# A change to a kernel

A Trainium2 kernel in raw Bass. Each change is traced through the code before it is run; then its result is given, and at the end why.

## The inputs

From the reference program:

~~~python
kernel_name = 'mk_gnn_preln_d2_gnn_r64_61bb0b'
~~~

The reference program's inputs, by name, type and shape:

~~~text
x: float32 [10000, 512]
src: int32 [15000]
dst: int32 [15000]
L0_gnn_W_l: float32 [3, 512, 512]
L0_gnn_W_r: float32 [3, 512, 512]
L0_gnn_b: float32 [3, 512]
L0_gnn_ln_g: float32 [3, 512]
L0_gnn_ln_b: float32 [3, 512]
L1_gnn_Ws_self: float32 [3, 512, 512]
L1_gnn_Ws_neigh: float32 [3, 512, 512]
L1_gnn_bs: float32 [3, 512]
~~~

## The kernel

This version passes the check below. Parts that the changes do not touch are left out, as marked.

~~~python
import concourse.bass as bass
from concourse import mybir
from contextlib import ExitStack
F32 = mybir.dt.float32
F32R = mybir.dt.float32r
BF16 = mybir.dt.bfloat16
I32 = mybir.dt.int32
ALU = mybir.AluOpType
ACT = mybir.ActivationFunctionType
AX = mybir.AxisListType
ds = bass.ds
P = 128
LN_EPS = 1e-5
def build_gnn(nc, x, src, dst, W_l, W_r, b0, ln_g, ln_b, Ws_self, Ws_neigh, b1, out):
    N, D = x.shape
    E = src.shape[0]
    KC = D // P
    LA, LB = W_l.shape[0], Ws_self.shape[0]
    L = LA + LB
    QUAD = 4
# ... lines 21 to 25 left out
    EC = E // EP
    CB = max(b for b in range(1, 7) if EC % (2 * b) == 0)
# ... lines 28 to 41 left out
    H = [nc.dram_tensor(f"h{l}", (rows_of[l] + 1, D), F32, kind="Internal").ap() for l in range(L)]
    x1_dram = nc.dram_tensor("x1", (NP, D), F32, kind="Internal").ap()
    ctx = ExitStack()
    with ctx:
        def sb(name, shape, dt):
            return ctx.enter_context(nc.sbuf_tensor(name, shape, dt))
        def sem(name):
            return ctx.enter_context(nc.semaphore(name))
        banks = [ctx.enter_context(nc.psum_tensor(f"bank{i}", [P, 512], F32)) for i in range(8)]
        N_CONSTS = 12
        A_COUNT = 2
        A_MID = A_COUNT + 2
        ROWS = 4
        GROUPS = NQ // ROWS
        assert NQ % ROWS == 0 and 2 * A_COUNT == ROWS and 2 * A_MID == 2 * ROWS
        STEPS = EC // (2 * A_COUNT * CB)
        assert EC == 2 * A_COUNT * CB * STEPS and NQ == 4 + 4 * (NQ // 2 - A_MID - 2)
# ... lines 59 to 70 left out
        zero_row = sb("zero_row", [1, D], F32)
        eps = sb("eps", [P, 1], F32)
        rank1 = sb("rank1", [P, K], F32)
        bias = sb("bias", [P, L, D], F32)
        gain = sb("gain", [P, LA, D], F32)
        shift = sb("shift", [P, LA, D], F32)
        bsum = sb("bsum", [P, LA], F32)
        G = sb("G", [P, QUAD, D], F32)
# ... lines 79 to 82 left out
        wspare, wspare_r = two_views("wspare", [P, 2, KC, D])
        wsum = sb("wsum", [P, 2 * KC], F32)
        wneg = sb("wneg", [P, 2 * KC], F32)
        OUT = sb("OUT", [P, QUAD, D], F32)
        wraw, wraw_r = two_views("wraw", [P, 2, KC, D])
        W, Wr = two_views("W", [P, 4, KC, D])
# ... lines 89 to 98 left out
        Y = sb("Y", [P, QUAD, D], F32)
# ... lines 100 to 106 left out
        work = sb("work", [P, 5, D], F32)
        HB, T1, T2, SQ = work[:, 0:2, :], work[:, 2, :], work[:, 3, :], work[:, 4, :]
# ... lines 109 to 130 left out
        edge_id = edges_b[:, :, 3].bitcast(I32)
        edge_dw = edges_b[:, :, 1:3]
        unit_i = sb("unit_i", [1, 2, NT], I32)
        stage_c = sb("stage_c", [P, LG, 2], I32)
        X = sb("X", [P, QUAD, KC, P], F32)
        XR = sb("XR", [P, QUAD, D], F32)
        xhi = sb("xhi", [P, 2, KC, P], F32R)
        xlo = sb("xlo", [P, 2, KC, P], F32R)
        vhi = sb("vhi", [P, KC, P], F32R)
        vlo = sb("vlo", [P, KC, P], F32R)
        stat = sb("stat", [P, 2, 4], F32)
        mvb = sb("mvb", [P, 2, QUAD, 6], F32)
        mv = sb("mv", [P, 2, QUAD, 2], F32)
        ms = sb("ms", [P, 2, 3, QUAD], F32)
        ystat = sb("ystat", [P, QUAD, 6], F32)
        flat_x = X[:, :, :, :].rearrange("p q c k -> p (q c k)")
        flat_xr = XR[:, :, :].rearrange("p q d -> p (q d)")
        flat_y = Y[:, :, :].rearrange("p q d -> p (q d)")
        ctab = flat_xr[:, 0:4 * EK].rearrange("p (c t) -> p c t", t=4)
        c_i = flat_xr[:, 4 * EK:8 * EK].bitcast(I32).rearrange("p (k c) -> p k c", k=4)
        c_f = flat_xr[:, 8 * EK:16 * EK].rearrange("p (k c) -> p k c", k=8)
        bk_eq = flat_x[:, 0:QUAD * EK].rearrange("p (b c) -> p b c", b=QUAD)
        bk_cum = flat_x[:, QUAD * EK:2 * QUAD * EK].rearrange("p (b c) -> p b c", b=QUAD)
        ones_row = flat_x[:, 2 * QUAD * EK:3 * QUAD * EK]
        bk_sum = flat_x[:, 3 * QUAD * EK:3 * QUAD * EK + EK]
        put_i = flat_x[:, 3 * QUAD * EK + EK:3 * QUAD * EK + 2 * EK].bitcast(I32)
        looked = flat_x[:, 3 * QUAD * EK + 2 * EK:3 * QUAD * EK + 2 * EK + 32 * LG] \
            .rearrange("p (c e t) -> p c e t", c=LG, e=2)
# ... lines 159 to 164 stand in the diff
        gstage = sb("gstage", [P, QUAD], I32)
        mstage = sb("mstage", [P, QUAD], I32)
        V = sb("V", [P, D], F32)
        wcen = [T1, T2, SQ, V[:, :]]
        XG = sb("XG", [P, 2, D], F32)
        XS = sb("XS", [P, 2, P], F32)
        stage_i = sb("stage_i", [P, QUAD], I32)
        xstage_i = sb("xstage_i", [P, 2], I32)
        xstage_f = sb("xstage_f", [P, 4], F32)
        astage = sb("astage", [P, 2 * QUAD], I32)
        pads_set = sem("pads_set")
        edges_loaded = sem("edges_loaded")
        consts_made = sem("consts_made")
        consts_cast = sem("consts_cast")
        dve_chain = sem("dve_chain")
        next_built = sem("next_built")
        next_stored = sem("next_stored")
        zero_rows = sem("zero_rows")
        cnt_built = sem("cnt_built")
        cnt_used = sem("cnt_used")
        cnt_done = sem("cnt_done")
        cnt_link = sem("cnt_link")
        nodes_counted = sem("nodes_counted")
        nodes_based = sem("nodes_based")
        tab_built = sem("tab_built")
        tab_stored = sem("tab_stored")
        perm_link = sem("perm_link")
        perm_built = sem("perm_built")
# ... lines 193 to 204 left out
        pm_staged = sem("pm_staged")
        pm_loaded = sem("pm_loaded")
        pm_done = sem("pm_done")
        free_chain = sem("free_chain")
        look_staged = sem("look_staged")
        look_loaded = sem("look_loaded")
        look_done = sem("look_done")
        buck_link = sem("buck_link")
        buck_counted = sem("buck_counted")
        buck_based = sem("buck_based")
        buck2_link = sem("buck2_link")
        edge_zeroed = sem("edge_zeroed")
        edge_placed = sem("edge_placed")
        put_staged = sem("put_staged")
        put_stored = sem("put_stored")
        edges_back = sem("edges_back")
        tables_ready = sem("tables_ready")
        vecs_loaded = sem("vecs_loaded")
        wraw_loaded = sem("wraw_loaded")
        w_summed = sem("w_summed")
        w_turned = sem("w_turned")
        w_copied = sem("w_copied")
        w_mean = sem("w_mean")
        w_centred = sem("w_centred")
        w_high = sem("w_high")
        w_low = sem("w_low")
        quads_ready = sem("quads_ready")
# ... lines 232 to 237 stand in the diff
        a_stored = [sem(f"a_stored{b}") for b in range(ROWS)]
        x_staged = sem("x_staged")
        y_staged = sem("y_staged")
        y_loaded = [sem(f"y_loaded{j}") for j in range(QUAD)]
        x1_ready = sem("x1_ready")
        x1_stored = [sem(f"x1_stored{j}") for j in range(QUAD)]
        y_mean = sem("y_mean")
        y_squared = sem("y_squared")
        y_rstd = sem("y_rstd")
        y_std = sem("y_std")
        y_norm = sem("y_norm")
        x0_loaded = [sem(f"x0_loaded{j}") for j in range(QUAD)]
        x_loaded = [sem(f"x_loaded{j}") for j in range(QUAD)]
        x1_loaded = [sem(f"x1_loaded{j}") for j in range(QUAD)]
        out_stored = [sem(f"out_stored{j}") for j in range(QUAD)]
        xt_ready = sem("xt_ready")
        xhi_ready = sem("xhi_ready")
        xlo_ready = sem("xlo_ready")
        xr_ready = sem("xr_ready")
        h_ready = sem("h_ready")
        hb_ready = sem("hb_ready")
        sq_ready = sem("sq_ready")
        std_ready = sem("std_ready")
        rstd_ready = sem("rstd_ready")
        h_scaled = sem("h_scaled")
        h_shifted = sem("h_shifted")
        out_ready = sem("out_ready")
# ... lines 265 to 295 left out
        def wait_alone(eng, name, value):
            eng.wait_ge(name, value)
            eng.sem_inc(waits_passed[eng.engine.name], 1)
# ... lines 299 to 318 left out
        def heavy_quads(eng, qh, others):
            with eng.Fori(0, others) as h:
                yield within(qh + h, 0, NQ - 2), h
            yield NQ - 1, others
        def is_last(q):
            return isinstance(q, int) and q == NQ - 1
# ... lines 325 to 361 left out
        def _(sp):
            def load_rows(b, row):
                sp.dma_start(rows_in_place[b], x[ds(row, QUAD * P), :].rearrange("(p c) d -> p c d", c=QUAD)).then_inc(a_loaded[b], 16)
            def store_rows(s, b, row):
                wait_alone(sp, a_out, QUAD * (s + 1))
                sp.dma_start(H[0][ds(row, QUAD * P), :].rearrange("(p c) d -> p c d", c=QUAD), rows_in_place[b]).then_inc(a_stored[b], 16)
# ... lines 368 to 371 left out
            for b in range(ROWS):
# ... lines 373 to 383 left out
            for l in range(LA):
                sp.dma_start(bias[:, l, :], b0[l, :].partition_broadcast(P)).then_inc(vecs_loaded, 16)
                sp.dma_start(gain[:, l, :], ln_g[l, :].partition_broadcast(P)).then_inc(vecs_loaded, 16)
                sp.dma_start(shift[:, l, :], ln_b[l, :].partition_broadcast(P)).then_inc(vecs_loaded, 16)
            for l in range(LB):
                sp.dma_start(bias[:, LA + l, :], b1[l, :].partition_broadcast(P)).then_inc(vecs_loaded, 16)
            sp.wait_ge(consts_made, N_CONSTS)
            for l in range(L):
                sp.dma_start(H[l][rows_of[l]:rows_of[l] + 1, :], zero_row[:, :]).then_inc(zero_rows, 16)
                if l:
                    sp.dma_start(H[l][TOP - P:TOP, :].rearrange("p (a d) -> p a d", a=2),
                                 zeros[:, 0:D // 2].unsqueeze(1).broadcast_to([P, 2, D // 2])).then_inc(zero_rows, 16)
            store_rows(0, 0, 0)
            def store_and_load(g):
                for b in range(ROWS):
                    s = ROWS * g + b + 1
                    store_rows(s, (b + 1) % ROWS, QUAD * P * s)
                    wait_alone(sp, a_stored[b], 16 * g + 16)
                    load_rows(b, QUAD * P * (s + ROWS - 1) if not isinstance(g, int) or b < ROWS - 1 else N - QUAD * P)
            with sp.Fori(0, GROUPS - 2) as g:
                store_and_load(g)
            store_and_load(GROUPS - 2)
            for s in range(NQ - ROWS + 1, NQ - 1):
                store_rows(s, s % ROWS, QUAD * P * s)
            sp.wait_ge(a_stored[(NQ - 2) % ROWS], 16 * GROUPS)
            store_rows(NQ - 1, ROWS - 1, N - QUAD * P)
            def load_tile(l, q, j):
# ... lines 411 to 415 left out
                if (l - 1 if isinstance(q, int) and q == 0 else l) < LA:
# ... lines 417 to 437 left out
            for l in range(L):
# ... lines 439 to 448 left out
                def quad(q, loads=False):
                    for j in range(QUAD):
# ... lines 451 to 457 left out
                        elif j < QUAD - 1:
                            store(l, q - 1 if isinstance(q, int) else within(q - 1, 0, NQ - 3), j + 1)
                        else:
                            store(l, q, 0)
                if l < L - 1:
                    with sp.Fori(1, NQ - 3) as q:
# ... lines 464 to 470 left out
                else:
                    with sp.Fori(1, NQ - 2) as q:
# ... lines 473 to 491 left out
        def _(pool):
            nc.gpsimd.memset(src_w[:, :], 0).then_inc(pads_set, 1)
            nc.gpsimd.memset(dst_w[:, :], FAR).then_inc(pads_set, 1)
            nc.gpsimd.iota(diff_i[:, :], [[1, P]], 0, -1).then_inc(consts_made, 1)
            nc.gpsimd.iota(iota_i[:, :], [[1, CH]], 0, 0).then_inc(consts_made, 1)
            nc.gpsimd.iota(nid_i[:, :], [[1, NT]], 0, NT).then_inc(consts_made, 1)
            nc.gpsimd.memset(ones[:, :], 1.0).then_inc(consts_made, 1)
            nc.gpsimd.memset(zeros[:, :], 0.0).then_inc(consts_made, 1)
            nc.gpsimd.memset(eps[:, :], LN_EPS).then_inc(consts_made, 1)
            nc.gpsimd.memset(zero_row[:, :], 0.0).then_inc(consts_made, 1)
            nc.gpsimd.memset(unit_i[:, :, :], 0).then_inc(consts_made, 1)
            nc.gpsimd.memset(stage_c[:, :, :], 0).then_inc(consts_made, 1)
            nc.gpsimd.memset(ntab[:, :, :], 0.0).then_inc(consts_made, 1)
            nc.gpsimd.memset(pos_node_i[:, :], 0).then_inc(consts_made, 1)
            nc.gpsimd.memset(pos_read_i[:, :], 0).then_inc(consts_made, 1)
            assert N_CONSTS == 12
# ... lines 508 to 535 left out
            with pool.If(general > 0):
                pool.wait_ge(tab_stored, 16)
                pool.wait_ge(edges_loaded, 64)
                for b in range(ROWS):
                    pool.wait_ge(a_stored[b], 16 * GROUPS)
# ... lines 541 to 543 left out
                with pool.Fori(0, EK // LG) as g:
# ... lines 545 to 558 left out
                with pool.Fori(0, EK // LG) as g:
# ... lines 560 to 607 left out
            def look(q, h):
# ... lines 609 to 617 left out
                with pool.If(q < qm):
                    rounds, past = (rounds0, 0) if isinstance(h, int) else rounds_of(pool, q)
                    with pool.Fori(0, rounds) as k:
# ... lines 621 to 657 left out
            def later_neighbours(l, q, slots, past, rounds):
                with pool.If(rounds > 1):
                    with pool.Fori(1, rounds) as k:
# ... lines 661 to 669 left out
            def begin_at_once(l):
# ... lines 671 to 673 left out
                with pool.If(rounds0 > 0):
                    for j in range(QUAD):
                        second_neighbour(l, qh, 0, j, 0)
                    with pool.If(rounds0 > 1):
                        with pool.Fori(1, rounds0) as k:
# ... lines 679 to 685 left out
            def light_quads(l):
# ... lines 687 to 711 left out
                with pool.If(plain_quads > 0):
                    with pool.Fori(0, plain_quads) as q:
                        plain(within(q, 0, NQ - 1))
                with pool.If(qh >= LEAD):
# ... lines 716 to 720 left out
                    else:
                        with pool.Fori(0, 2) as h:
# ... lines 723 to 727 left out
                    with pool.If(rounds0 > 1):
                        with pool.Fori(1, rounds0) as k:
# ... lines 730 to 734 left out
                    with pool.If(rounds0 < K - 1):
                        with pool.Fori(0, K - 1 - rounds0) as k:
# ... lines 737 to 743 left out
            def gather_units(l, q, h, j):
                if j % 2:
                    return
                with pool.If(general > 0):
# ... lines 748 to 750 left out
                    with pool.Fori(0, within(units + units_too, 1, 2 * (E // UNIT + 1))) as k:
# ... lines 752 to 758 left out
                        for c in range(2):
                            pool.indirect_dma_start(
                                out=XG[:, c, :], out_offset=None, in_=H[l],
# ... lines 762 to 793 left out
            def scatter_out(q, j, later):
                n = QUAD * q + j
                if not isinstance(q, int):
# ... lines 797 to 818 left out
            def heavy_steps(l):
# ... lines 820 to 822 left out
                with pool.Fori(0, nh) as h:
# ... lines 824 to 862 left out
            for b in range(ROWS):
                pool.wait_ge(a_stored[b], 16 * GROUPS)
            pool.wait_ge(pos_ready, 1)
            for l in range(L):
# ... lines 867 to 877 left out
                else:
                    begin_at_once(l)
                    begun(l)
                    if l == 1:
                        with pool.Fori(1, nh) as h:
# ... lines 883 to 893 left out
        def _(pe):
# ... lines 895 to 898 left out
            with pe.Fori(0, EC // (2 * CB)) as i:
# ... lines 900 to 912 left out
            def permute():
                perm = banks[1][:, 0:NT]
                mm(perm, zeros[:, 0:P], zeros[:, 0:NT], start=True, stop=False, skip_group_check=True)
                with pe.Fori(0, NQ // 2) as i:
# ... lines 917 to 966 left out
            def sum_edges(l, q, h, j):
                with pe.If(general > 0):
# ... lines 969 to 974 left out
                    with pe.Fori(0, units) as k:
# ... lines 976 to 978 left out
                        for c in range(2):
                            last = mm(psV[:, :], XS[:, c, :], XG[:, c, :], start=False, stop=False, skip_group_check=True)
# ... lines 981 to 983 left out
            def turn_v(l, q, h, j):
                pe.wait_ge(v_ready, QUAD * (l * nh + h) + j + 1 + V_CREDIT)
                for c in range(KC):
                    last = nc.tensor.transpose(psVT[:, c * P:(c + 1) * P], V[:, c * P:(c + 1) * P], ident[:, :])
# ... lines 988 to 1027 left out
            for l in range(L):
                pe.wait_ge(w_low, 8 * l + KC)
                with pe.If(qh > 0):
                    with pe.Fori(0, qh) as q:
# ... lines 1032 to 1043 left out
        def _(act):
            def split_weights():
                for m in range(2):
                    for c in range(KC):
                        act.wait_ge(w_turned, KC * m + c + 1)
                        if m:
                            act.wait_ge(w_low, c + 1)
                        nc.scalar.activation(wcen[c], banks[4 + c][:, :], ACT.Copy,
                                             accum_out=wsum[:, c:c + 1]).then_inc(w_copied, 1)
                    for c in range(KC):
                        act.wait_ge(w_centred, KC * m + c + 1)
                        nc.scalar.copy(w_part(0, 2 * m)[:, c, :], wcen[c]).then_inc(w_high, 1)
            def copy_next_weights(l, first):
                for k in (first, first + 1):
                    act.wait_ge(w_turned, 8 * l + k + 1)
                    nc.scalar.activation(w_full(l, 1 - k // KC)[:, k % KC, :], banks[6 + k % 2][:, :], ACT.Copy,
                                         accum_out=wsum[:, k:k + 1]).then_inc(w_copied, 1)
            def high_next_weights(l, m, chunks):
                for c in chunks:
                    full = w_full(l, m)[:, c, :]
                    high = w_part(l, 2 * m)[:, c, :]
                    if l < LA:
                        k = KC * (1 - m) + c
                        act.wait_ge(w_mean, 2 + 3 * (l - 1) + (1 if m else 2 + c // 2))
                        nc.scalar.activation(high, full, ACT.Identity, bias=wneg[:, k:k + 1]).then_inc(w_high, 1)
                    else:
                        act.wait_ge(w_summed, l + 1)
                        nc.scalar.copy(high, full).then_inc(w_high, 1)
            act.wait_ge(edges_loaded, 64)
            for k in range(K):
# ... lines 1074 to 1093 stand in the diff
            act.sem_inc(out_ready, OUT_CREDIT)
            act.sem_inc(xr_ready, XR_CREDIT)
            act.sem_inc(y_std, LAG)
            act.sem_inc(y_squared, LAG)
            for j in range(QUAD):
                act.sem_inc(out_stored[j], 16)
            def split(l, q, j):
                n = (l * NQ + q) * QUAD + j
                act.wait_ge(xt_ready, n + 1)
                b = parity(l, q, j)
                act.wait_ge(h_ready, (n if ends(q, j) else n + 1) + H_CREDIT - 2)
                nc.scalar.copy(xhi[:, b, :, :].rearrange("p c k -> p (c k)"), psT[b][:, :]).then_inc(xhi_ready, count(q, j))
                if l < LA:
                    if l < LA - 1:
                        act.wait_ge(out_ready, n + 1)
                    else:
                        act.wait_ge(out_ready, l * NT + j + 1)
                        act.wait_ge(x1_ready, QUAD * q + j + 1)
                    nc.scalar.copy(XR[:, j, :], X[:, j, :, :].rearrange("p c k -> p (c k)")).then_inc(xr_ready, count(q, j))
                    if l == 0 and not is_last(q):
                        nc.scalar.copy(gstage[:, j:j + 1], pos_read_i[:, ds(QUAD * q + QUAD + j, 1)]).then_inc(x_staged, 1)
            def own_part(l, q, h, j):
                hn = QUAD * (l * nh + h) + j
                if l == 0 and j == 0:
                    wait_alone(act, tabs_done, h + 1)
                act.wait_ge(*x_in(l, q, j))
                wait_alone(act, v_ready, (hn if ends(q, j) else hn + 1) + V_CREDIT - T_CREDIT)
                nc.scalar.activation(T[:, parity(l, q, j), :], X[:, j, :, :].rearrange("p c k -> p (c k)"), ACT.Copy,
                                     scale=own_t[:, ds(QUAD * q + j, 1)]).then_inc(t_ready, count(q, j))
            def normalise_x1(l, q, j):
                act.wait_ge(y_norm, QUAD * q + j + 1 + LAG)
                act.wait_ge(out_stored[j], 16 * ((LA - 1) * turns(j) + q) + 16)
                nc.scalar.activation(OUT[:, j, :], Y[:, j, :], ACT.Relu, bias=ystat[:, j, 5:6],
                                     scale=ystat[:, j, 4:5]).then_inc(out_ready, count(q, j))
            def x1_root(l, q, j):
                act.wait_ge(y_mean, QUAD * q + j + 1 + LAG)
                nc.scalar.activation(SQ, Y[:, j, :], ACT.Square, bias=ystat[:, j, 1:2],
                                     accum_out=ystat[:, j, 2:3]).then_inc(y_squared, count(q, j))
                act.wait_ge(y_squared, QUAD * q + j + 1 + LAG)
                nc.scalar.activation(ystat[:, j, 3:4], ystat[:, j, 2:3], ACT.Sqrt,
                                     bias=eps[:, 0:1], scale=1.0 / D).then_inc(y_std, count(q, j))
            def back(l, q, j):
# ... lines 1136 to 1138 left out
                if l < LA:
                    nc.scalar.activation(SQ, HB[:, b, :], ACT.Square,
                                         accum_out=stat[:, b, 0:1]).then_inc(sq_ready, count(q, j))
                    act.wait_ge(sq_ready, n + 1)
                    nc.scalar.activation(stat[:, b, 1:2], stat[:, b, 0:1], ACT.Sqrt,
                                         bias=eps[:, 0:1], scale=1.0 / D).then_inc(std_ready, count(q, j))
# ... lines 1145 to 1156 left out
            def tile(l, q, j, h=None):
                weights_next = h is not None and is_last(q) and l < L - 1
                turned_next = weights_next and l + 1 < LA
                coming = following(l, q, j)
                if h is None:
# ... lines 1162 to 1177 left out
                if h is not None and coming:
# ... lines 1179 to 1191 left out
            for l in range(L):
                with act.If(qh > 0):
                    with act.Fori(0, qh) as q:
# ... lines 1195 to 1208 left out
        def _(dve):
# ... lines 1210 to 1219 left out
            dve.wait_ge(consts_made, N_CONSTS)
            v.tensor_copy(nid[:, :], nid_i[:, :])
            v.tensor_copy(iota_b[:, :], iota_i[:, 0:P])
            v.tensor_copy(iota[:, :], iota_i[:, :])
            link(v.tensor_copy(diff[:, :], diff_i[:, :]))
            v.tensor_scalar(ident[:, :], diff[:, :], 0.0, None, ALU.is_equal)
            v.tensor_scalar(rank1[:, :], iota[:, 0:K], 1.0, None, ALU.add)
            v.tensor_scalar(real[:, :], nid[:, :], float(N), None, ALU.is_lt)
            v.tensor_scalar(below[:, :], diff[:, :], 0.0, None, ALU.is_gt).then_inc(consts_cast, 1)
            sf, df, af, bf, ns_e, self_e, e1, e2, snf, dnf = (e_f[:, k, :] for k in range(10))
            dve.wait_ge(edges_loaded, 64)
            v.tensor_copy(sf, src_w[:, 0:EC])
            link(v.tensor_copy(df, dst_w[:, 0:EC]))
            link(v.tensor_scalar(e1, df, 1.0 / NT, 0.5 / NT - 0.5, ALU.mult, ALU.add))
            link(v.tensor_copy(e_i[:, :], e1))
            v.tensor_tensor(self_b[:, :], sf, df, ALU.is_equal)
            link(v.tensor_copy(af, e_i[:, :]))
            v.tensor_tensor(self_e, sf, df, ALU.is_equal)
            link(v.scalar_tensor_tensor(bf, af, -float(NT), df, ALU.mult, ALU.add))
            link(v.tensor_scalar(e1, bf, float(NT), None, ALU.is_ge))
            link(v.scalar_tensor_tensor(e1, bf, 0.0, e1, ALU.is_lt, ALU.subtract))
            v.tensor_tensor(da_b[:, :], af, e1, ALU.subtract)
            link(v.scalar_tensor_tensor(db_b[:, :], e1, float(NT), bf, ALU.mult, ALU.add))
            def count_step(i, b):
                if not isinstance(i, int) or i > 1:
                    dve.wait_ge(cnt_used, i - 1)
                cols = ds(i * CB, CB)
                v.tensor_tensor(oh_b[:, b, :, 0, :], bc_out(iota_b[0:EP, 0:NT], CB), bc_in(db_b[:, cols], NT),
                                ALU.is_equal).then_inc(cnt_link, 1)
                v.tensor_tensor(oh_a[:, b, :, :], bc_out(iota_b[0:EP, :], CB), bc_in(da_b[:, cols], P), ALU.is_equal)
# ... lines 1250 to 1280 stand in the diff
            link(v.tensor_copy(dnf, dst_w[:, 1:EC + 1]))
            v.tensor_tensor(e2, dnf, df, ALU.is_lt)
            link(v.tensor_tensor(e1, snf, dnf, ALU.is_equal))
            link(v.tensor_tensor(e1, self_e, e1, ALU.is_gt))
            link(v.tensor_tensor(snf, dnf, df, ALU.is_equal))
            link(v.tensor_tensor(e1, e1, snf, ALU.mult))
            link(v.tensor_tensor(e1, e1, e2, ALU.max))
            v.tensor_reduce(nsm[0:EP, 21:22], e1, AX.X, ALU.add)
            for i in range(1, A_COUNT):
# ... lines 1290 to 1300 stand in the diff
            v.tensor_scalar(two, ns, 1.5, None, ALU.is_ge)
            v.tensor_scalar(three, ns, 2.5, None, ALU.is_ge)
            link(v.scalar_tensor_tensor(heavy, ns, 0.5, t1, ALU.is_gt, ALU.max))
            link(v.tensor_tensor(heavy, heavy, real[:, :], ALU.mult))
            v.tensor_reduce(nsm[:, 22:23], ns, AX.X, ALU.max)
            v.tensor_tensor_scan(hcum, ones[:, 0:NT], heavy, 0.0, ALU.mult, ALU.add)
            v.tensor_tensor_scan(bcum, ones[:, 0:NT], two, 0.0, ALU.mult, ALU.add)
# ... lines 1308 to 1316 stand in the diff
            link(v.tensor_copy(nsm[:, 0:10], banks[3][:, 0:10]))
            link(v.tensor_scalar(nsm[:, 10:11], nsm[:, 4:5], -1.0, float(TOP), ALU.mult, ALU.add))
            v.tensor_tensor(nsm[:, 18:19], nsm[:, 10:11], nsm[:, 5:6], ALU.add)
            v.tensor_tensor(nsm[:, 11:12], nsm[:, 6:7], nsm[:, 5:6], ALU.subtract)
            v.tensor_scalar(nsm[:, 12:13], nsm[:, 6:7], -1.0, None, ALU.mult)
            v.tensor_tensor(nsm[:, 19:20], nsm[:, 10:11], nsm[:, 6:7], ALU.add)
            v.tensor_tensor(nsm[:, 13:14], nsm[:, 8:9], nsm[:, 9:10], ALU.add)
            v.scalar_tensor_tensor(hcum, hcum, nsm[:, 0:1], heavy, ALU.add, ALU.subtract)
            v.scalar_tensor_tensor(bcum, bcum, nsm[:, 1:2], two, ALU.add, ALU.subtract)
            link(v.scalar_tensor_tensor(ccum, ccum, nsm[:, 2:3], three, ALU.add, ALU.subtract))
            v.tensor_scalar(nsm[:, 14:15], nsm[:, 13:14], 0.5, None, ALU.is_lt)
            link(v.scalar_tensor_tensor(first, fcum, nsm[:, 3:4], cntf, ALU.add, ALU.subtract))
            v.tensor_scalar(first_i[:, :], first, float(E - 1), None, ALU.min).then_inc(first_ready, 1)
            v.scalar_tensor_tensor(t1, nid[:, :], float(TOP), hcum, ALU.is_lt, ALU.mult)
            link(v.scalar_tensor_tensor(t0, hcum, 2.0, bcum, ALU.mult, ALU.subtract))
            link(v.scalar_tensor_tensor(t0, t0, nsm[:, 18:19], nid[:, :], ALU.add, ALU.subtract))
            link(v.tensor_tensor(pos, nid[:, :], t1, ALU.subtract))
            link(v.tensor_tensor(t0, t0, heavy, ALU.mult))
            v.scalar_tensor_tensor(t1, bcum, 2.0, ccum, ALU.mult, ALU.subtract)
            link(v.tensor_tensor(pos, pos, t0, ALU.add))
            link(v.scalar_tensor_tensor(t1, t1, nsm[:, 11:12], hcum, ALU.add, ALU.subtract))
            link(v.tensor_tensor(t1, t1, two, ALU.mult))
            v.scalar_tensor_tensor(t0, ccum, 2.0, bcum, ALU.mult, ALU.subtract)
            link(v.tensor_tensor(pos, pos, t1, ALU.add))
            link(v.scalar_tensor_tensor(t0, t0, nsm[:, 12:13], three, ALU.add, ALU.mult))
            link(v.tensor_tensor(pos, pos, t0, ALU.add))
            v.tensor_scalar(t1, pos, float(TOP), -2.0 * P, ALU.is_ge, ALU.mult)
# ... lines 1344 to 1356 stand in the diff
            v.tensor_copy(ntab[:, :, 1], inv)
# ... lines 1358 to 1364 stand in the diff
                link(v.tensor_scalar(out, small_i[0:1, 1:2], float(most), None, ALU.min))
            top, lead, n_lead, more, multi, any_m, q_m, n_m, t_two, t_three, again, n_two, n_three = (
# ... lines 1367 to 1373 stand in the diff
            link(v.tensor_scalar(n_lead, lead, -1.0, float(NQ), ALU.mult, ALU.add))
            v.tensor_copy(scal_i[0:1, 0:1], lead)
            v.tensor_copy(scal_i[0:1, 5:6], n_lead)
            v.tensor_scalar(scal_i[0:1, 8:9], lead, -1.0, float(NQ - 1), ALU.mult, ALU.add)
            link(v.tensor_scalar(more, top, -1.0, 0.0, ALU.add, ALU.max))
            link(v.tensor_tensor(more, more, regular, ALU.mult))
            v.tensor_scalar(any_m, more, 0.5, None, ALU.is_gt)
            quad_of(multi, n_two, 9, NQ)
            link(v.tensor_tensor(q_m, multi, any_m, ALU.mult))
            v.tensor_copy(scal_i[0:1, 2:3], q_m)
            quad_of(t_three, n_three, 9, NQ)
            link(v.tensor_scalar(again, more, -1.0, 0.0, ALU.add, ALU.max))
            v.tensor_scalar(rt[0:1, 0, :], iota[0:1, 0:NQ], q_m, None, ALU.is_lt)
            link(v.tensor_scalar(rt[0:1, 1, :], iota[0:1, 0:NQ], t_three, again, ALU.is_lt, ALU.mult))
            link(v.tensor_tensor(rt[0:1, 2, :], rt[0:1, 0, :], rt[0:1, 1, :], ALU.add))
            link(v.scalar_tensor_tensor(rt[0:1, 2, :], iota[0:1, 0:NQ], lead, rt[0:1, 2, :], ALU.is_ge, ALU.mult))
            link(v.tensor_tensor_scan(rt[0:1, 3, :], ones[0:1, 0:NQ], rt[0:1, 2, :], 0.0, ALU.mult, ALU.add))
            v.memset(rnd_i[0:1, :, NQ:NQ + 1], 0)
            v.tensor_tensor(rnd_i[0:1, 1, 0:NQ], rt[0:1, 3, :], rt[0:1, 2, :], ALU.subtract)
            v.tensor_copy(scal_i[0:1, 3:4], rt[0:1, 3, NQ - 1:NQ])
            link(v.scalar_tensor_tensor(rt[0:1, 4, :], iota[0:1, 0:NQ], lead, rt[0:1, 2, :], ALU.is_equal, ALU.mult))
            v.tensor_reduce(scal_f[0:1, 13:14], rt[0:1, 4, :], AX.X, ALU.add)
            link(v.tensor_tensor(rt[0:1, 5, :], rt[0:1, 2, :], rt[0:1, 4, :], ALU.subtract))
            v.tensor_scalar(prev_i[0:1, :], iota[0:1, 0:NQ], -1.0, 0.0, ALU.add, ALU.max)
            v.tensor_copy(rnd_i[0:1, 0, 0:NQ], rt[0:1, 5, :])
            v.tensor_copy(scal_i[0:1, 6:7], scal_f[0:1, 13:14])
            link(v.tensor_scalar(n_m, lead, float(LEAD) - 0.5, float(-LEAD), ALU.is_gt, ALU.mult))
# ... lines 1401 to 1404 left out
            def weights():
                dve.wait_ge(wraw_loaded, 32 * KC)
                v.tensor_tensor(wraw[:, 1, :, :].rearrange("p c n -> p (c n)"),
                                wraw[:, 1, :, :].rearrange("p c n -> p (c n)"),
                                wraw[:, 0, :, :].rearrange("p c n -> p (c n)"), ALU.add).then_inc(w_summed, 1)
                for m in range(2):
                    i = KC * m
                    dve.wait_ge(w_copied, i + KC)
                    v.tensor_scalar(wneg[:, 0:KC], wsum[:, 0:KC], -1.0 / D, None, ALU.mult).then_inc(w_mean, 1)
                    dve.wait_ge(w_mean, m + 1)
                    for c in range(KC):
                        v.tensor_scalar(wcen[c], wcen[c], wneg[:, c:c + 1], None,
                                        ALU.add).then_inc(w_centred, 1)
                    for c in range(KC):
                        dve.wait_ge(w_high, i + c + 1)
                        v.tensor_tensor(w_part(0, 2 * m + 1)[:, c, :], wcen[c], w_part(0, 2 * m)[:, c, :].bitcast(F32),
                                        ALU.subtract).then_inc(w_low, 1)
            weights()
            def perm_step(i, b):
                if not isinstance(i, int) or i > 1:
                    dve.wait_ge(perm_used, i - 1)
                cols = ds(i * QUAD, QUAD)
                oh = perm_oh[:, b, :, :]
                v.tensor_tensor(oh[:, :, P:], bc_out(iota[:, 0:NT], QUAD), bc_in(qt_f[:, 0, cols], NT),
                                ALU.is_equal).then_inc(perm_link, 1)
                v.tensor_tensor(oh[:, :, 0:P], bc_out(iota[:, 0:P], QUAD), bc_in(qt_f[:, 1, cols], P), ALU.is_equal)
                dve.wait_ge(perm_link, i + 1)
# ... lines 1432 to 1446 stand in the diff
            v.tensor_copy(pos_node_i[:, 0:NT], banks[1][:, 0:NT])
            link(v.tensor_copy(pos_f[:, :], banks[1][:, 0:NT]))
            v.tensor_scalar(pos_read_i[:, 0:NT], pos_f[:, :], float(N - 1), None, ALU.min).then_inc(pos_ready, 1)
            dve.wait_ge(vecs_loaded, 16 * (3 * LA + LB))
            link(v.tensor_reduce(bsum[:, :], bias[:, 0:LA, :], AX.X, ALU.add))
            link(v.tensor_scalar(bsum[:, :], bsum[:, :], -1.0 / D, None, ALU.mult))
            for l in range(LA):
                link(v.tensor_scalar(bias[:, l, :], bias[:, l, :], bsum[:, l:l + 1], None, ALU.add))
            general = is_general(dve)
            qh, nh = first_heavy(dve)
            others = other_heavy(dve)
            qm, rounds_all = first_multi(dve)
            freed = [0]
            def link2(ins):
                freed[0] += 1
                ins.then_inc(free_chain, 1)
                dve.wait_ge(free_chain, freed[0])
            with dve.If(general > 0):
                c_bk, c_lo, c_pl, c_ph, c_pos, c_ok, c_put, _c = (c_f[:, k, :] for k in range(8))
                for b in range(ROWS):
                    dve.wait_ge(a_stored[b], 16 * GROUPS)
                v.memset(cnt_pb[:, :], 0.0)
                v.memset(ones_row[:, :], 1.0)
                link2(v.memset(c_ok, 0.0))
                link2(v.tensor_copy(c_ok[0:EP, :], ns_e))
                dve.wait_ge(look_done, EK // LG)
                link2(v.tensor_copy(c_i[:, 0, :], ctab[:, :, 2]))
# ... lines 1474 to 1485 left out
                with dve.Fori(0, nh) as k:
# ... lines 1487 to 1534 left out
                with dve.Fori(0, nh) as k:
# ... lines 1536 to 1568 left out
            def reciprocal_std(l, q, j):
                dve.wait_ge(std_ready, (l * NQ + q) * QUAD + j + 1)
                b = parity(l, q, j)
                v.reciprocal(stat[:, b, 2:3], stat[:, b, 1:2]).then_inc(rstd_ready, count(q, j))
            def scale(l, q, j):
# ... lines 1574 to 1580 left out
            def residual(l, q, j):
# ... lines 1582 to 1587 left out
                else:
# ... lines 1589 to 1591 left out
                    v.scalar_tensor_tensor(Y[:, j, :], T2, 0.0, XR[:, j, :], ALU.max, ALU.add,
                                           accum_out=ystat[:, j, 0:1]).then_inc(x1_ready, count(q, j))
            def x1_mean(l, q, j):
                dve.wait_ge(x1_ready, QUAD * q + j + 1 + LAG)
                v.tensor_scalar(ystat[:, j, 1:2], ystat[:, j, 0:1], -1.0 / D, None, ALU.mult).then_inc(y_mean, count(q, j))
            def x1_reciprocal_std(l, q, j):
                dve.wait_ge(y_std, QUAD * q + j + 1 + LAG)
                v.reciprocal(ystat[:, j, 4:5], ystat[:, j, 3:4]).then_inc(y_rstd, count(q, j))
# ... lines 1600 to 1602 left out
            def add_bias(l, q, j):
# ... lines 1604 to 1608 left out
                v.tensor_tensor(HB[:, b, :], psH[b][:, :], bias[:, l, :], ALU.add).then_inc(hb_ready, count(q, j))
# ... lines 1610 to 1627 left out
            def mean_next_weights(l, first, count):
                dve.wait_ge(w_copied, 8 * l + first + count)
                v.tensor_scalar(wneg[:, first:first + count], wsum[:, first:first + count], -1.0 / D, None,
# ... lines 1631 to 1641 left out
            def complete(l, q, h, j):
# ... lines 1643 to 1656 left out
                v.scalar_tensor_tensor(V[:, :], G[:, j, :], share, T[:, b, :], ALU.mult, ALU.add).then_inc(v_ready, count(q, j))
# ... lines 1658 to 1688 left out
            def tile(l, q, j, h=None):
                bias_first = [(1, add_bias)] if l < L - 1 else []
                weights_next = h is not None and is_last(q) and l < L - 1
                if h is None:
                    lagged(l, q, j, *bias_first, *([(2, scale)] if l < LA else []))
# ... lines 1694 to 1696 left out
                else:
# ... lines 1698 to 1707 left out
                    if l < LA:
                        lagged(l, q, j, (2, scale), (2, shift_up))
# ... lines 1710 to 1721 left out
            def last_tiles(l):
                q, j = NQ - 1, QUAD - 1
                two_back, back = slots(q)[-3:-1]
                if l < LA - 1:
                    scale(l, q, back)
# ... lines 1727 to 1730 left out
                if l < LA - 1:
                    reciprocal_std(l, q, j)
                    scale(l, q, j)
                    shift_up(l, q, j)
                    residual(l, q, j)
                if l == LA - 1:
                    for k, k_back in ((back, two_back), (j, back)):
                        scale(l, q, k)
# ... lines 1739 to 1750 left out
            for l in range(L):
                with dve.If(qh > 0):
                    with dve.Fori(0, qh) as q:
# ... lines 1754 to 1780 left out
~~~

## The check

Each version is built for the chip and then run in the instruction-level simulator with its race detector on. The run must end, and the outputs must be finite and agree with the reference within bounds. A version can fail by a data race, a semaphore race, a deadlock, NaN or inf, wrong values, a read of memory that it has not written, or a refusal by the build. The simulator fills memory that was never written with NaN and refuses most reads of bytes that still belong to an earlier tile.

## Change 1, to the kernel above

~~~diff
--- before.py
+++ after.py
@@ -159,6 +159,7 @@
         put_r = flat_y[:, 0:4 * EK].rearrange("p (c t) -> p c t", t=4)
         ub = flat_y[:, 4 * EK:4 * EK + 7 * NT].rearrange("p (k c) -> p k c", k=7)
         cnt_pb = flat_y[:, 4 * EK + 7 * NT:4 * EK + 8 * NT]
+        sums = sb("sums", [P, 2, 2, QUAD], F32)
         rows_in_place = [X[:, :, :, :].rearrange("p q c k -> p q (c k)"), XR[:, :, :], G[:, :, :], OUT[:, :, :]]
         T = sb("T", [P, 2, D], F32)
         next_w = T[0:EP, :, :].rearrange("p a d -> p (a d)")[:, 0:EC * K].rearrange("p (c k) -> p c k", k=K)
@@ -232,6 +233,8 @@
         a_loaded = [sem(f"a_loaded{b}") for b in range(ROWS)]
         a_stats = sem("a_stats")
         a_link = sem("a_link")
+        a_link2 = sem("a_link2")
+        a_summed = sem("a_summed")
         a_std = sem("a_std")
         a_norm = sem("a_norm")
         a_out = sem("a_out")
@@ -1074,20 +1077,37 @@
                 last = nc.scalar.copy(next_w[:, :, k], src_w[:, k:k + EC])
             last.then_inc(next_built, 1)
             def normalise(g, b):
-                s, two = ROWS * g + b, b % 2
-                act.wait_ge(a_stats, s + 1)
-                nc.scalar.activation(ms[:, two, 0, :], mv[:, two, :, 1], ACT.Sqrt, bias=eps[:, 0:1]).then_inc(a_std, 1)
+                s, two = ROWS * (g if isinstance(g, int) else g + 2) + b, b % 2
+                if not isinstance(g, int):
+                    act.wait_ge(a_stats, ROWS * g + b + 1)
+                    nc.scalar.activation(ms[:, two, 0, :], mv[:, two, :, 1], ACT.Sqrt,
+                                         bias=eps[:, 0:1]).then_inc(a_std, 1)
                 act.wait_ge(a_norm, s + 1)
                 for j in range(QUAD):
                     nc.scalar.activation(rows_in_place[b][:, j, :], rows_in_place[b][:, j, :], ACT.Relu,
                                          bias=ms[:, two, 2, j:j + 1], scale=ms[:, two, 1, j:j + 1]).then_inc(a_out, 1)
-            for g in range(2):
+            spare = [work[:, k, :] for k in range(5)] + [V[:, :], XG[:, 0, :], XG[:, 1, :]]
+            def sum_rows(g, b):
+                s, two = ROWS * g + b, b % 2
+                act.wait_ge(a_loaded[b], 16 * g + 16)
+                for k, (func, scale, bias) in enumerate(((ACT.Copy, -1.0 / D, None), (ACT.Square, 1.0, 0))):
+                    for j in range(QUAD):
+                        shifted = {} if bias is None else {"bias": sums[:, two, bias, j:j + 1]}
+                        nc.scalar.activation(spare[QUAD * k + j], rows_in_place[b][:, j, :], func, scale=scale,
+                                             accum_out=sums[:, two, k, j:j + 1], **shifted).then_inc(a_summed, 1)
+                    act.wait_ge(a_summed, QUAD * (2 * s + k + 1))
+                nc.scalar.activation(ms[:, two, 0, :], sums[:, two, 1, :], ACT.Sqrt, bias=eps[:, 0:1],
+                                     scale=1.0 / D).then_inc(a_std, 1)
+            act.wait_ge(consts_made, N_CONSTS)
+            sum_rows(0, 0)
+            for s in range(2 * ROWS):
+                if s + 1 < 2 * ROWS:
+                    sum_rows((s + 1) // ROWS, (s + 1) % ROWS)
+                normalise(s // ROWS, s % ROWS)
+            split_weights()
+            with act.Fori(0, GROUPS - 2) as k:
                 for b in range(ROWS):
-                    normalise(g, b)
-            split_weights()
-            with act.Fori(2, GROUPS) as g:
-                for b in range(ROWS):
-                    normalise(g, b)
+                    normalise(k, b)
             act.wait_ge(quads_ready, 1)
             qh, nh = first_heavy(act)
             others = other_heavy(act)
@@ -1250,31 +1270,37 @@
                 dve.wait_ge(cnt_link, i + 1)
                 v.tensor_tensor(oh_b[:, b, :, 1, :], oh_b[:, b, :, 0, :], bc_in(self_b[:, cols], NT),
                                 ALU.mult).then_inc(cnt_built, 1)
-            def moments(g, b):
-                s, two = ROWS * g + b, b % 2
-                if not isinstance(g, int) or s > 1:
-                    dve.wait_ge(a_out, QUAD * (s - 1))
-                dve.wait_ge(a_loaded[b], 16 * g + 16)
+            def moments(k, b):
+                s, two = ROWS * (k + 2) + b, b % 2
+                dve.wait_ge(a_out, QUAD * (s - 1))
+                dve.wait_ge(a_loaded[b], 16 * (k + 2) + 16)
                 for j in range(QUAD):
                     v.bn_stats(mvb[:, two, j, :], rows_in_place[b][:, j, :]).then_inc(a_link, 1)
-                wait_alone(dve, a_link, (QUAD + 1) * s + QUAD)
+                wait_alone(dve, a_link, (QUAD + 1) * (ROWS * k + b) + QUAD)
                 for j in range(QUAD):
                     last = v.bn_aggr(mv[:, two, j, :], mvb[:, two, j, :])
                 last.then_inc(a_stats, 1)
-            def scales(g, b):
-                s, two = ROWS * g + b, b % 2
+            def scales(k, b):
+                s, two = ROWS * (k + 2) + b, b % 2
                 dve.wait_ge(a_std, s + 1)
                 v.reciprocal(ms[:, two, 1, :], ms[:, two, 0, :]).then_inc(a_link, 1)
-                dve.wait_ge(a_link, (QUAD + 1) * s + QUAD + 1)
+                dve.wait_ge(a_link, (QUAD + 1) * (ROWS * k + b) + QUAD + 1)
                 v.scalar_tensor_tensor(ms[:, two, 2, :], mv[:, two, :, 0], -1.0, ms[:, two, 1, :], ALU.mult,
                                        ALU.mult).then_inc(a_norm, 1)
+            def first_scales(s):
+                two = s % 2
+                dve.wait_ge(a_std, s + 1)
+                if s > 1:
+                    dve.wait_ge(a_out, QUAD * (s - 1))
+                v.reciprocal(ms[:, two, 1, :], ms[:, two, 0, :]).then_inc(a_link2, 1)
+                dve.wait_ge(a_link2, s + 1)
+                v.tensor_tensor(ms[:, two, 2, :], sums[:, two, 0, :], ms[:, two, 1, :], ALU.mult).then_inc(a_norm, 1)
             def counts(i):
                 for b in (2 * i, 2 * i + 1):
-                    moments(0, b)
                     for k in range(STEPS * b, STEPS * (b + 1)):
                         count_step(k, k % 2)
-                        if k % STEPS == 0:
-                            scales(0, b)
+                        if k % STEPS == STEPS // 2:
+                            first_scales(b)
             counts(0)
             v.tensor_copy(snf, src_w[:, 1:EC + 1])
             v.tensor_tensor(ns_e, sf, df, ALU.not_equal)
@@ -1290,11 +1316,10 @@
                 counts(i)
             hcum, bcum, ccum, fcum, cntf, loops, ns, inv, heavy, two, three, own, t0, pos, t1, first = (
                 nd[:, k, :] for k in range(16))
-            moments(1, 0)
             dve.wait_ge(cnt_done, 1)
             v.tensor_copy(loops, banks[2][:, NT:2 * NT])
             link(v.tensor_copy(cntf, banks[2][:, 0:NT]))
-            scales(1, 0)
+            first_scales(4)
             v.tensor_tensor(ns, cntf, loops, ALU.subtract)
             v.tensor_scalar(t0, cntf, 1.0, None, ALU.max)
             link(v.tensor_scalar(t1, cntf, 0.5, None, ALU.is_lt))
@@ -1308,9 +1333,8 @@
             link(v.tensor_tensor_scan(ccum, ones[:, 0:NT], three, 0.0, ALU.mult, ALU.add))
             v.tensor_scalar(nsm[:, 20:21], nsm[:, 22:23], K + 0.5, None, ALU.is_gt)
             v.tensor_tensor_scan(fcum, ones[:, 0:NT], cntf, 0.0, ALU.mult, ALU.add).then_inc(nodes_counted, 1)
-            moments(1, 1)
             link(v.reciprocal(inv, t0))
-            scales(1, 1)
+            first_scales(5)
             link(v.tensor_tensor(t0, loops, inv, ALU.mult))
             link(v.scalar_tensor_tensor(own, t0, -1.0, heavy, ALU.add, ALU.mult))
             dve.wait_ge(nodes_based, 1)
@@ -1344,13 +1368,12 @@
             link(v.tensor_scalar(t0, pos, float(TOP - P), float(P), ALU.is_ge, ALU.mult))
             link(v.tensor_tensor(t0, t0, t1, ALU.add))
             link(v.tensor_tensor(pos, pos, t0, ALU.add))
-            moments(1, 2)
             link(v.tensor_copy(qt_i[:, 0, :], pos))
             v.tensor_scalar(qt_i[:, 1, :], qt_i[:, 0, :], 7, None, ALU.arith_shift_right)
             link(v.tensor_scalar(qt_i[:, 2, :], qt_i[:, 0, :], P - 1, None, ALU.bitwise_and))
             v.tensor_copy(qt_f[:, 0, :], qt_i[:, 1, :])
             link(v.tensor_copy(qt_f[:, 1, :], qt_i[:, 2, :]))
-            scales(1, 2)
+            first_scales(6)
             link(v.tensor_scalar(t1, ns, nsm[:, 14:15], None, ALU.mult))
             v.tensor_tensor(nvalid[:, :, :], bc_out(rank1[:, :], NT), bc_in(t1, K), ALU.is_le)
             v.tensor_copy(ntab[:, :, 0], pos)
@@ -1358,7 +1381,6 @@
             v.tensor_copy(ntab[:, :, 2], own)
             link(v.scalar_tensor_tensor(t0, pos, -float(NP), real[:, :], ALU.add, ALU.mult))
             v.tensor_scalar(ntab[:, :, 5].bitcast(I32), t0, float(NP), None, ALU.add).then_inc(tab_built, 1)
-            moments(1, 3)
             def quad_of(out, value, shift, most):
                 link(v.tensor_copy(small_i[0:1, 0:1], value))
                 link(v.tensor_scalar(small_i[0:1, 1:2], small_i[0:1, 0:1], shift, None, ALU.arith_shift_right))
@@ -1367,7 +1389,7 @@
                 scal_f[0:1, k:k + 1] for k in range(13))
             regular = nsm[0:1, 14:15]
             link(v.tensor_reduce(top, banks[3][0:1, P:2 * P], AX.X, ALU.max))
-            scales(1, 3)
+            first_scales(7)
             v.tensor_scalar(n_two, nsm[0:1, 18:19], float(QUAD * P - 1), None, ALU.add)
             v.tensor_scalar(n_three, nsm[0:1, 19:20], float(QUAD * P - 1), None, ALU.add)
             quad_of(lead, nsm[0:1, 10:11], 9, NQ - 2)
@@ -1432,15 +1454,15 @@
                 v.tensor_tensor(oh[:, :, P:], oh[:, :, P:], bc_in(nid[:, cols], NT), ALU.mult).then_inc(perm_built, 1)
             for b in range(2):
                 perm_step(b, b)
-            with dve.Fori(2, GROUPS - 1) as g:
+            with dve.Fori(0, GROUPS - 3) as k:
                 for b in range(ROWS):
-                    moments(g, b)
-                    perm_step(2 * ROWS * (g - 2) + 2 + 2 * b, 0)
-                    scales(g, b)
-                    perm_step(2 * ROWS * (g - 2) + 3 + 2 * b, 1)
+                    moments(k, b)
+                    perm_step(2 * ROWS * k + 2 + 2 * b, 0)
+                    scales(k, b)
+                    perm_step(2 * ROWS * k + 3 + 2 * b, 1)
             for b in range(ROWS):
-                moments(GROUPS - 1, b)
-                scales(GROUPS - 1, b)
+                moments(GROUPS - 3, b)
+                scales(GROUPS - 3, b)
             for b in range(2):
                 perm_step(NQ - 2 + b, b)
             dve.wait_ge(perm_done, 1)
~~~

### Trace

1. Diff inventory, in order.
- New SBUF `sums` [P, 2, 2, QUAD] F32, 64 bytes per partition.
- New semaphores `a_link2` and `a_summed`.
- ACT: `normalise` is renumbered. New `sum_rows` uses `spare` (work 0..4, V, XG 0..1), `sums`, `ms[:, two, 0]` and `a_std`. A `consts_made` wait is added. The first eight stages are interleaved, and the later loop is `Fori(0, GROUPS - 2)`.
- DVE: `moments` and `scales` are renumbered by k = g - 2. New `first_scales` serves stages 0..7. `counts` loses `moments`.
- Five printed sites lose `moments(1, b)` or swap `scales(1, b)` for `first_scales(4..7)`.
- The perm loop becomes `Fori(0, GROUPS - 3)`, with a tail at GROUPS - 3.

2. Arithmetic. The Copy pass has scale -1/D, so `sums[:, two, 0, j]` = -mean. The Square pass has scale 1 and bias `sums[:, two, 0, j:j+1]`, so its accumulator holds the sum of (x - mean)^2. Sqrt with scale 1/D and bias eps gives std. `first_scales` makes ms1 = 1/std and ms2 = (-mean)·rstd, the same scale and bias that `scales` makes from `mv`. The loop names `scale` and `bias` are local to `sum_rows`, and `bias=0` selects index 0, because the test is `is None`. The values agree.

3. Operands. ACTIVATE takes a pointer bias and gives an accumulator output, per the Trainium skill's ScalarE page. Everything is fp32 in SBUF. The shapes are [P, D] into [P, D], with [P, 1] accumulators; the Sqrt is [P, 4] to [P, 4]. Legal. The growth of 64 bytes and two semaphores is small.

4. Does Square read its bias before the Copy accumulator lands? Each pass makes four increments of `a_summed`, then `act.wait_ge(a_summed, QUAD * (2 * s + k + 1))`. Stage 0 waits for 4, then 8. Stage 1 waits for 12, then 16. Stage 7 waits for 60, then 64. Each stage adds 8, so every wait needs all increments issued so far. Sqrt follows the second wait, and the rewrite of `spare` by the next stage also follows it. Closed.

5. Is `eps` written before its first direct use on ACT? `act.wait_ge(consts_made, N_CONSTS)` stands before `sum_rows(0, 0)`. Pool makes exactly 12 increments, the `eps` memset among them. Closed.

6. Are the rows loaded when ACT reads them? `act.wait_ge(a_loaded[b], 16 * g + 16)` asks for 16 for stages 0..3 and 32 for 4..7. The in-place Relu of stage s comes after both `a_summed` waits of that stage. The reload of buffer b follows `a_stored[b]`, whose store waits for `a_out`. Closed.

7. Parity reuse of `sums` and `ms[:, two, 0]`. ACT order is sum0, sum1, norm0, sum2, norm1, sum3, norm2, and so on. sum2 overwrites `sums[:, 0]`, which DVE reads in `first_scales(0)`. norm0 has passed `a_norm` >= 1, which is raised by the tensor_tensor that reads `sums`, itself behind the reciprocal through `a_link2`. A middle case: sum5 follows norm3, which waited `a_norm` >= 4. sum7 follows norm5, with `a_norm` >= 6. Closed.

8. Reuse of ms1 and ms2. `first_scales(s)` for s > 1 waits `a_out` >= 4(s - 1). At s = 2 that is 4, so norm0 is finished. At s = 7 it is 24, so norm5 is finished. `a_link2` rises by one per call and is awaited at s + 1. The calls run in the order 0..3 in `counts`, then 4, 5, 6, 7.

9. Does `counts` call each stage once? b runs 0, 1 and then 2, 3 with A_COUNT = 2. Within STEPS consecutive k, `k % STEPS == STEPS // 2` holds exactly once, also for STEPS = 1. Closed.

10. Can the interleave deadlock? sum4 needs the second load of buffer 0. SP issues it after `store_rows(1, 1, ...)`, which waits `a_out` >= 8, meaning norm1. ACT issues norm1 and norm2 before sum4. sum5 needs the store of stage 2 (`a_out` 12, norm2). sum7 needs the store of stage 4 (`a_out` 20, norm4), and norm5 already precedes sum7. On DVE, `first_scales(4)` needs sum4, behind norm2, which needs only `first_scales(2)`. `first_scales(7)` needs sum7, behind norm5, and then `a_out` 24. `cnt_done` comes from PE, fed by count steps whose stage waits are met as above. `split_weights` follows norm7, and DVE reaches `weights()` after `first_scales(7)`. No cycle.

11. Renumbered steady stages. k = 0, b = 0: s = 8. DVE waits `a_out` >= 28 and `a_loaded[0]` >= 48. `a_link` starts from zero: the wait is 4, then 5 after the reciprocal. `a_stats` becomes 1, and ACT waits ROWS·0 + 0 + 1 = 1. `a_std` becomes 9 and `scales` waits 9; `a_norm` becomes 9 and ACT waits 9. At k = 1, b = 2: s = 14, `a_link` 34 then 35, `a_stats` 7. The last is k = GROUPS - 3, b = 3: s = 4·GROUPS - 1. ACT's loop makes GROUPS - 2 trips; DVE makes GROUPS - 3 plus the tail. The perm index 8k + 2 + 2b starts at 2, as 8(g - 2) + 2 did at g = 2. Counts match.

12. Handover at stage 8. ACT writes `ms[:, 0, 0]` after norm7, so `a_norm` >= 8 covers the reader in `first_scales(6)`. DVE's reciprocal of stage 8 writes ms1 parity 0 after `a_out` 28, so norm6 is done. `mv` and `mvb` have no earlier user in the printed lines. Closed.

13. Did removed `moments` blocks carry a wait that a neighbour used? After `fcum`, `reciprocal(inv, t0)` reads a t0 already linked. `qt_i` copies a linked `pos`. The first count step follows the linked `db_b`. The `top` reduction is linked and touches none of the removed buffers. No orphan among printed neighbours.

14. `spare` against other users. T1, T2, SQ and V are rewritten by `split_weights` later on ACT, past `a_summed` 64. HB is first written by DVE in the layers, behind w_high and w_low work that follows `split_weights`. Pool writes XG in the layers only after `a_stored[b] >= 16 * GROUPS`, which is past all normalising. One item stays open: lines 89 to 98, 100 to 106 and 109 to 130 are left out and may hold early views over `work`. The printed views over V and the declaration of XG show no early user, and no printed line places `nd`, `e_f` or the one-hot buffers in `work`.

15. Forecast. No fault was found. The riskiest new access is the early ACT write into `work`, V and XG; self-ordering closes through the `a_summed` waits, and the later users are behind `split_weights` or `a_stored`. A hidden alias of `work` would be a data race, the main remaining doubt. A pass is expected.

Verdict before the run: it passes the check (chance of passing: 77 in 100).

### Result

The version passed the check. It also gave the right result on a Trainium2 chip.

## Why change 1 passed

A near version failed with a data race:

~~~text
RaceCondition: Single-core race (core 0)
READ(eps) without proper synchronization with prior op WRITE(eps) which is Pool instruction #13, but this READ is only synchronized with Pool instructions through #6.
Prior Instruction I-1559 :  PL Memset out=[dt.float32@eps_set:[[1, 128], [1, 1]]] mode=Const constant=925353388  update:S[consts_made]++1
Current Instruction I-15856 : ACT Activation wait:S[a_summed]>=8 out=[dt.float32@ms_set:[[24, 128], [1, 4]]] in=[dt.float32@sums_set+4:[[16, 128], [1, 4]], dt.float32@eps_set:[[1, 128], [1, 1]], 0.001953125, 0] func=ActivationFunctionType.Sqrt  update:S[a_std]++1
~~~

From that version to this one:

~~~diff
--- before.py
+++ after.py
@@ -1099,4 +1099,5 @@
                 nc.scalar.activation(ms[:, two, 0, :], sums[:, two, 1, :], ACT.Sqrt, bias=eps[:, 0:1],
                                      scale=1.0 / D).then_inc(a_std, 1)
+            act.wait_ge(consts_made, N_CONSTS)
             sum_rows(0, 0)
             for s in range(2 * ROWS):
~~~

The change takes the first eight square roots off the DVE path. Before it, ACT's `Sqrt` with `bias=eps[:, 0:1]` waited on `a_stats`. DVE raises `a_stats` only after `dve.wait_ge(consts_made, N_CONSTS)`, so the Pool memset of `eps` was ordered through DVE.

The new `sum_rows` waits only on `a_loaded` and `a_summed`, which the input loads and ACT itself raise. Neither orders `eps` for the stage 0 `Sqrt`. The line that does is `act.wait_ge(consts_made, N_CONSTS)` before `sum_rows(0, 0)`. Its value 12 equals all the Pool increments of `consts_made`, so the wait cannot pass before the `eps` memset.

The near version lacks exactly that line. Its message names the pair: Pool I-1559 writes `eps`, and ACT I-15856, the stage 0 `Sqrt` waiting `S[a_summed]>=8`, reads it. ACT was synchronised only through Pool #6, while the write is #13. The rule comes from the message: a read needs synchronisation with the other engine's write.

The rest holds in the code. The `a_summed` waits order accumulator to bias to root. `a_norm` guards reuse of `sums` and of `ms[:, two, 0]`, and `a_out` guards reuse of `ms[:, two, 1]` and `ms[:, two, 2]`.

The trace in hindsight. The forecast was right. Step 5 decided it: it asks who writes `eps` before ACT's direct read, names the added wait, and counts 12 increments. The list recounts to 12. Step 15 ranks the early writes into `work`, V and XG as riskiest, whereas the near version shows the danger was in `eps`, which step 5 had closed. Step 14 rests partly on left-out lines for aliases of `work`. The simulator pass settles that its race detector found no unordered access there, and the separate chip run gave the right result. The interleave that steps 7 and 10 count ran to the end in the passing version.

To carry over. When a computation moves to an engine that no longer waits on the former producer, check each constant it reads for a wait on that engine, since the removed wait may have been the only ordering with the constant's writer.
